# A change to a kernel

A Trainium2 kernel in raw Bass. Each change is traced through the code before it is run; then its result is given, and at the end why.

## The inputs

The reference program's inputs, by name, type and shape:

~~~text
x: float32 [8, 1024, 1024]
ctx_512: float32 [8, 64, 256]
L0_xattn_Wq: float32 [1024, 1024]
L0_xattn_Wkv_expand: float32 [2048, 256]
L0_xattn_Wout: float32 [1024, 1024]
L0_ffn_weight: bfloat16 [1024, 1024]
~~~

## The kernel

This version passes the check below. Parts that the changes do not touch are left out, as marked.

~~~python
from contextlib import ExitStack
import concourse.bass as bass
from concourse import mybir
F32 = mybir.dt.float32
F16 = mybir.dt.float16
BF16 = mybir.dt.bfloat16
U32 = mybir.dt.uint32
ALU = mybir.AluOpType
ACT = mybir.ActivationFunctionType
AX = mybir.AxisListType
ROWS_MAX = bass.bass_isa.ReduceOp.max
P = 128
# ... lines 13 to 16 left out
M_SCALE = 2.0 ** -20
N_SCALE = 2.0 ** -14
XN_SCALE = 2.0 ** 10
P_SCALE = 2.0 ** 14
# ... lines 21 to 26 left out
def xattn_ffn_kernel(nc, x, ctx, Wq, Wkv, Wout, Wffn, out):
    B, S, H = x.shape
    SK, L = ctx.shape[1:]
    NH = H // HD
    NP = NH // 2
    CT = H // P
    LT = L // P
    TB = S // P
    T = B * TB
    KEYS = B * SK
    HALF = 512
    assert SK == HD and NP == CT and KEYS == HALF and TB == 8
    x_rows = x.rearrange("b s h -> (b s) h")
    out_rows = out.rearrange("b s h -> (b s) h")
    with ExitStack() as scope:
        def sb(name, shape, dt):
            return scope.enter_context(nc.sbuf_tensor(name, shape, dt))
        def sem(name):
            return scope.enter_context(nc.semaphore(name))
        x1_dram = nc.dram_tensor("x1_scratch", [T * P, H], F32, kind="Internal").ap()
        kv_dram = nc.dram_tensor("kv_scratch", [2, P, 2 * NP, KEYS], F16, kind="Internal").ap()
        wq_stack = sb("wq_stack", [P, NH, H], F16)
        wo_t = sb("wo_t", [P, 2, NP, H], F16)
        m_buf = sb("m_buf", [P, 2, CT, H], F16)
        n_buf = sb("n_buf", [P, 2, NP, H], F16)
        k_hilo = sb("k_hilo", [P, NH, SK], F16)
        k_lohi = sb("k_lohi", [P, NH, SK], F16)
        v_diag = sb("v_diag", [P, 2, NP, P], F16)
        w8_raw = sb("w8_raw", [P, CT, H], BF16)
# ... lines 56 to 69 stand in the diff
        minus_half = sb("minus_half", [P, T], F32)
        amax4 = sb("amax4", [P, 4], F32)
        wout_sums = sb("wout_sums", [P, CT], F32)
# ... lines 73 to 84 left out
        neg_mean = [sb(f"neg_mean{i}", [P, 1], F32) for i in (0, 1)]
# ... lines 86 to 92 left out
        peak1 = sb("peak1", [P, T], F32)
# ... lines 94 to 96 left out
        ps_s = scope.enter_context(nc.psum_tensor("ps_s", [P, H], F32))
        ps_o = scope.enter_context(nc.psum_tensor("ps_o", [P, H], F32))
        ps_x = scope.enter_context(nc.psum_tensor("ps_x", [P, H], F32))
        ps_p = scope.enter_context(nc.psum_tensor("ps_p", [P, H], F32))
# ... lines 101 to 143 left out
        kv_stored = sem("kv_stored")
        got_k = sem("got_k")
        got_v = sem("got_v")
        got_xa = [sem("got_xa0"), sem("got_xa1")]
        got_xr = [sem("got_xr0"), sem("got_xr1")]
# ... lines 149 to 160 stand in the diff
        p_ready = sem("p_ready")
        o_full = sem("o_full")
        x1_ready = sem("x1_ready")
# ... lines 164 to 173 left out
        dev_ready = sem("dev_ready")
        x1_done = sem("x1_done")
# ... lines 176 to 186 left out
        w8_full = sem("w8_full")
        w8_read = sem("w8_read")
# ... lines 189 to 200 left out
        sum_ready = sem("sum_ready")
        out_stored = [sem(f"out_stored{i}") for i in range(8)]
        wq_flat = wq_stack[:].rearrange("p h c -> p (h c)")
# ... lines 204 to 210 stand in the diff
        v_t, u_t, g_t, a_t = ([flat_n[:, i * 2048:(i + 1) * 2048].bitcast(F32) for i in (k, k + 1)] for k in (0, 2, 4, 6))
        r_t = [tile_space[:, 10, :].bitcast(BF16)[:, i * H:(i + 1) * H] for i in (0, 1)]
        rt_t = [tile_space[:, 11, :].bitcast(BF16)[:, i * H:(i + 1) * H] for i in (0, 1)]
        y_t = [tile_space[:, 12, :].bitcast(BF16)[:, i * H:(i + 1) * H] for i in (0, 1)]
        r_ps = [ps_x[:, 0:HALF].bitcast(BF16), ps_p[:, 0:HALF].bitcast(BF16)]
        y_ps = [ps_s, ps_o]
        slots0 = [ps_s, ps_o, ps_x, ps_p]
        USES0 = 13
# ... lines 219 to 232 stand in the diff
            step(b, 0, 0, b * TB)
            if unroll:
                for tt in range(1, 5):
                    step(b, tt, tt % 2, b * TB + tt)
            else:
                with eng.Fori(0, 2) as j:
                    step(b, 2 * j + 1, 1, b * TB + 2 * j + 1)
                    step(b, 2 * j + 2, 0, b * TB + 2 * j + 2)
            for tt in range(5, TB):
                step(b, tt, tt % 2, b * TB + tt)
        @block.sync
        def _(sp):
# ... lines 245 to 260 left out
            def load_x(to, got, t, e):
                sp.dma_start(to[e], x_rows[bass.ds(t * P, P), :]).then_inc(got[e], 16)
            def load_k(of):
                for to, swap in ((k_hilo, 0), (k_lohi, 1)):
                    for s, rows in enumerate((EVEN, ODD)):
                        for e in range(2):
                            sp.dma_start(to[rows].rearrange("d (j e) k -> d e j k", e=2)[:, e],
# ... lines 268 to 276 left out
                    sp.dma_start(wq_heads(1)[odd_to, pairs, :], src[ODD]).then_inc(wq_moved[i], 16)
            for i in range(4):
                sp.wait_ge(wq_split, i + 1)
# ... lines 280 to 285 stand in the diff
            load_x(xa, got_xa, 1, 1)
            sp.wait_ge(wq_moved[3], 64)
# ... lines 288 to 322 stand in the diff
            batch(sp, B - 1, step, unroll=True)
            sp.wait_ge(x1_ready, T + 1)
# ... lines 325 to 336 stand in the diff
                sp.dma_start(out_rows[bass.ds(t * P, P), :], x2[i]).then_inc(out_stored[i], 16)
            with sp.Fori(0, T // X2 - 1) as q:
                for i in range(X2):
                    store_out(q * X2 + i, i)
                    if i % 2:
                        for k in (i - 1, i):
                            sp.wait_ge(out_stored[k], q * 16 + 16)
                            load_x1((q + 1) * X2 + k, k)
            for i in range(X2):
                store_out(T - X2 + i, i)
            for i in range(X2):
                sp.wait_ge(out_stored[i], 16 * (T // X2))
            sp.wait_ge(kv_stored, 64)
        @block.gpsimd
        def _(pool):
# ... lines 352 to 360 left out
            nc.gpsimd.tensor_copy(ident_bf[:], ident[:]).then_inc(const_made, 1)
# ... lines 362 to 385 left out
            with pool.Fori(0, T // X2) as q:
                for i in range(X2):
                    pool.wait_ge(y_ready, q * X2 + i + 1)
                    nc.gpsimd.tensor_tensor(x2[i], x2[i], y_t[i % 2], ALU.add).then_inc(sum_ready, 1)
        @block.tensor
        def _(pe):
# ... lines 392 to 400 left out
            to = next_slot()
            for lt in range(LT):
                for a in range(KEYS // P):
                    mm = nc.tensor.transpose(to[:, (lt * 4 + a) * P:(lt * 4 + a + 1) * P],
                                             ctx_f[:, a, lt * P:(lt + 1) * P], ident[:])
            mm.then_inc(turned, 1)
            def turn_wkv(q):
                pe.wait_ge(got_wkv[q], 16)
                to = next_slot()
                for lt in range(LT):
                    for a in range(4):
                        mm = nc.tensor.transpose(to[:, (lt * 4 + a) * P:(lt * 4 + a + 1) * P],
                                                 wkv_f[:, 4 * q + a, lt * P:(lt + 1) * P], ident[:])
                mm.then_inc(turned, 1)
            def expand(g2):
                to = next_slot()
                for half in range(2):
                    g = 2 * g2 + half
                    for lt in range(LT):
                        mm = nc.tensor.matmul(to[:, half * HALF:(half + 1) * HALF],
                                              wkv_t[:, lt, g * P:(g + 1) * P], ctx_t[:, lt, :],
                                              start=(lt == 0), stop=(lt == LT - 1))
                mm.then_inc(turned, 1)
            for i in range(2):
                turn_wkv(2 * i)
                turn_wkv(2 * i + 1)
                pe.wait_ge(turned_read, use[0])
# ... lines 428 to 451 stand in the diff
                        for half in range(2):
                            cols = slice(half * HALF, (half + 1) * HALF)
                            mm = nc.tensor.matmul(to[:, cols], left[:, ls, c * P:(c + 1) * P], right[:, rs, c, cols],
                                                  start=(c == 0 and i == 0),
                                                  stop=(c == CT - 1 and i == len(PASSES) - 1))
                    if c == CT - 1:
                        mm.then_inc(full, 1)
                    weave(c + 1)
            def turn(to, tile, full, by=ident):
                for c in range(CT):
                    mm = nc.tensor.transpose(to[:, c * P:(c + 1) * P], tile[:, c * P:(c + 1) * P], by[:])
# ... lines 463 to 511 stand in the diff
                to = (ps_s, ps_o)[j % 2]
                for a in range(CT):
                    mm = nc.tensor.transpose(to[:, a * P:(a + 1) * P], wout_f[:, a, j * P:(j + 1) * P], ident[:])
                mm.then_inc(wt_full, 1)
# ... lines 516 to 522 left out
            for c in range(CT):
                make_m(c, c // 2)
                if c == 1:
# ... lines 526 to 544 stand in the diff
                if not first:
                    pe.wait_ge(rt_ready, t - 1)
                turn(r_ps[e], r_t[e], r_full, ident_bf)
            def linear(t, e, first, between=lambda: None):
# ... lines 549 to 551 left out
                for c in range(CT):
                    for half in range(2):
                        cols = slice(half * HALF, (half + 1) * HALF)
                        mm = nc.tensor.matmul(y_ps[e][:, cols], rt_t[e][:, c * P:(c + 1) * P], w8_t[:, c, cols],
                                              start=(c == 0), stop=(c == CT - 1))
                    if c == CT // 2:
                        between()
                mm.then_inc(y_full, 1)
            pe.wait_ge(w8_read, CT)
# ... lines 561 to 574 left out
        def _(act):
            def copy_out(n, to):
                act.wait_ge(turned, n + 1)
                nc.scalar.activation(to, slots0[n % 4][:].rearrange("p (a k) -> p a k", a=2),
                                     ACT.Copy).then_inc(turned_read, 1)
            def split_wq_hi(i):
                pairs = slice(2 * i, 2 * i + 2)
                nc.scalar.activation(wq_nat_hi[:, pairs, :], wq_f[:, pairs, :], ACT.Copy,
                                     scale=to_f16[:, 0:1]).then_inc(wq_hi, 1)
            def copy_wkv(n, q):
                copy_out(n, wkv_t[:, :, q * HALF:(q + 1) * HALF])
            def copy_kv(n, to, g2):
                copy_out(n, to[:, 2 * g2:2 * g2 + 2, :])
# ... lines 588 to 600 left out
            for i in range(2):
                part = slice(4 * i, 4 * i + 4)
                nc.scalar.activation(k_hi_t[:, part, :], k_f[:, part, :], ACT.Copy, scale=to_f16[:, 1:2]).then_inc(k_hi, 1)
# ... lines 604 to 606 left out
            for a in range(CT):
                if a % 4 == 0:
                    act.wait_ge(got_wout[a // 4], 16)
                if a > 0:
# ... lines 611 to 631 stand in the diff
                else:
                    act.wait_ge(w8_ready, a)
# ... lines 634 to 670 stand in the diff
                                     scale=to_f16[:, 2:3]).then_inc(wt_hi, 1)
            act.wait_ge(scales_made, 3)
            for c in range(CT):
                take_m(c, c // 2)
# ... lines 675 to 685 stand in the diff
            batch(act, B - 1, step, unroll=True)
            copy_w8(CT - 1)
            deviations(T - 1, 1)
            def values(t, i, e, first):
                act.wait_ge(got_x1[i], (t - i) * (16 // X2) + 16)
                if not first:
                    act.wait_ge(g_done, t - 1)
                nc.scalar.activation(u_t[e], x2[i], ACT.Identity, bias=quant_b20[:, bass.ds(t, 1)],
                                     scale=quant_a20[:, bass.ds(t, 1)]).then_inc(u_ready, 1)
                if e == 0 and not is_step(t, 0):
                    if not first:
                        act.wait_ge(a_done, t - 1)
                    nc.scalar.activation(v_t[e], x2[i], ACT.Identity, bias=quant_b[:, bass.ds(t, 1)],
                                         scale=quant_a[:, bass.ds(t, 1)]).then_inc(v_ready, 1)
            def copy_rt(t, e, first):
# ... lines 701 to 703 left out
                nc.scalar.activation(rt_t[e], r_ps[e], ACT.Copy).then_inc(rt_ready, 1)
            def scaled(t, e, first):
# ... lines 706 to 708 left out
                nc.scalar.activation(y_t[e], y_ps[e][:], ACT.Copy, scale=small[:, 8:9]).then_inc(y_ready, 1)
# ... lines 710 to 715 left out
            def step2(t, i, first=False):
                e, ahead = i % 2, (i + 5) % X2
# ... lines 718 to 730 left out
        def _(dve):
# ... lines 732 to 744 left out
            for i in range(4):
                dve.wait_ge(got_wq[i], 16)
                nc.vector.tensor_reduce(small[:, 4 + i:5 + i], wq_f[:, 2 * i:2 * i + 2, :], AX.XY, ALU.max,
# ... lines 748 to 750 left out
            nc.vector.tensor_reduce(amax4[:, 0:1], small[:, 4:8], AX.X, ALU.max).then_inc(amax_rows, 1)
            powers(slice(0, 1), 1)
            def split_wq_lo(i):
                pairs = slice(2 * i, 2 * i + 2)
                dve.wait_ge(wq_hi, i + 1)
                nc.vector.scalar_tensor_tensor(out=wq_nat_lo[i], in0=wq_f[:, pairs, :], scalar=to_f16[:, 0:1],
                                               in1=wq_nat_hi[:, pairs, :], op0=ALU.mult,
                                               op1=ALU.subtract).then_inc(wq_split, 1)
            split_wq_lo(0)
            dve.wait_ge(turned_read, 7)
            nc.vector.tensor_reduce(amax4[:, 1:2], k_f, AX.XY, ALU.max, apply_absolute_value=True).then_inc(amax_rows, 1)
            split_wq_lo(1)
            powers(slice(1, 2), 2)
            then(nc.vector.tensor_scalar(score_scale[:], from_f16[:, 0:1], from_f16[:, 1:2],
                                         1.0 / (M_SCALE * XN_SCALE * HD ** 0.5), ALU.mult, ALU.mult))
            split_wq_lo(2)
            split_wq_lo(3)
            for i in range(2):
                part = slice(4 * i, 4 * i + 4)
                dve.wait_ge(k_hi, i + 1)
                lo = nc.vector.scalar_tensor_tensor(out=k_lo_t[:, part, :], in0=k_f[:, part, :], scalar=to_f16[:, 1:2],
                                                    in1=k_hi_t[:, part, :], op0=ALU.mult, op1=ALU.subtract)
                lo.then_inc((dve_step, k_split)[i], 1)
# ... lines 774 to 789 stand in the diff
                    nc.vector.bn_stats(stats_a[:, half, :], xa[e][:, half * HALF:(half + 1) * HALF]).then_inc(a_stats, 1)
                dve.wait_ge(a_stats, 2 * t + 2)
                nc.vector.memset(wait_carrier[:], 0.0)
                nc.vector.bn_aggr(mv_a[e][:], stats_a[:].rearrange("p a b -> p (a b)")).then_inc(a_aggr, 1)
                dve.wait_ge(a_aggr, t + 1)
                nc.vector.tensor_scalar(veps[e][:], mv_a[e][:, 1:2], LN_EPS, None, ALU.add).then_inc(var_ready, 1)
            def normalise(t, e):
                dve.wait_ge(rstd_ready, t + 1)
                nc.vector.tensor_scalar(xn[e], xa[e], mv_a[e][:, 0:1], rstd[e][:], ALU.subtract,
                                        ALU.mult).then_inc(xn_ready, 1)
# ... lines 800 to 803 left out
            def mask_scores(t):
                dve.wait_ge(s_full, t + 1)
                nc.vector.tensor_tensor(heads(ps_s[:]), heads(ps_s[:]),
                                        causal[:].unsqueeze(1).to_broadcast([P, NH, SK]), ALU.add).then_inc(masked, 1)
            def maxima(t, masks=None):
                if masks is None:
                    dve.wait_ge(s_full, t + 1)
                else:
                    dve.wait_ge(masked, masks)
                nc.vector.tensor_reduce(hmax[:], heads(ps_s[:]), AX.X, ALU.max).then_inc(max_done, 1)
                dve.wait_ge(max_done, t + 1)
                nc.vector.tensor_tensor(heads(sub), heads(ps_s[:]), across(hmax[:]), ALU.subtract).then_inc(s_read, 1)
            def sums(t):
                dve.wait_ge(exp_done, t + 1)
                nc.vector.tensor_reduce(hsum[:], heads(ex), AX.X, ALU.add).then_inc(sum_done, 1)
            def probabilities(t):
# ... lines 820 to 822 left out
                nc.vector.tensor_tensor(heads(pr), heads(ex), across(hinv[:]), ALU.mult).then_inc(p_ready, 1)
            def residual(t, e, stored=True):
                dve.wait_ge(o_full, t + 1)
                dve.wait_ge(got_xr[e], (t - e) * 8 + 16)
                if stored:
                    dve.wait_ge(x1_stored[e], (t - e) * 8)
                nc.vector.scalar_tensor_tensor(out=x1[e], in0=ps_o[:], scalar=out_scale[:], in1=xr[e], op0=ALU.mult,
                                               op1=ALU.add).then_inc(x1_ready, 1)
            def statistics(t, e):
                dve.wait_ge(x1_ready, t + 2)
                for half in range(2):
                    nc.vector.bn_stats(stats_b[:, half, :], x1[e][:, half * HALF:(half + 1) * HALF]).then_inc(b_stats, 1)
                dve.wait_ge(b_stats, 2 * t + 2)
                nc.vector.memset(wait_carrier[:], 0.0)
                nc.vector.bn_aggr(mv_b[:], stats_b[:].rearrange("p a b -> p (a b)")).then_inc(b_aggr, 1)
                dve.wait_ge(b_aggr, t + 1)
# ... lines 839 to 847 stand in the diff
                then(nc.vector.scalar_tensor_tensor(out=s, in0=g, scalar=ROUND_LEAST, in1=v, op0=ALU.max, op1=ALU.add))
                return nc.vector.scalar_tensor_tensor(out=rounded, in0=g, scalar=ROUND_LEAST, in1=s, op0=ALU.max,
                                                      op1=ALU.subtract)
            def quantise_w8(a):
# ... lines 852 to 854 left out
                then(nc.vector.scalar_tensor_tensor(out=s, in0=w, scalar=SPLIT16, in1=w, op0=ALU.mult, op1=ALU.subtract))
                then(nc.vector.scalar_tensor_tensor(out=v, in0=w, scalar=SPLIT16, in1=s, op0=ALU.mult, op1=ALU.subtract))
                then(nc.vector.tensor_scalar(u, v, ROUND_SHIFT, None, ALU.mult))
                if a >= 2:
                    dve.wait_ge(w8_full, a - 1)
                round_e4m3(w8_q[a % 2], v, u, w, s).then_inc(w8_ready, 1)
                dve.wait_ge(w8_ready, a + 1)
# ... lines 862 to 898 stand in the diff
                        mask_scores(t + 1)
# ... lines 900 to 916 stand in the diff
                    nc.vector.tensor_reduce(small[:, 0:1], w8_raw[:], AX.XY, ALU.max,
                                            apply_absolute_value=True).then_inc(w_amax_rows, 1)
                if known and t == 6:
                    dve.wait_ge(w_amax_done, 1)
                    then(nc.vector.tensor_scalar(small[:, 4:5], small[:, 1:2], 1.0 / E4M3_MAX, 1e-12, ALU.mult, ALU.max))
                    nc.vector.reciprocal(small[:, 5:6], small[:, 4:5]).then_inc(w_scale_made, 1)
                if last:
# ... lines 924 to 930 stand in the diff
                nc.vector.scalar_tensor_tensor(out=wo_t[:, 1, j, :], in0=(ps_s, ps_o)[j % 2][:], scalar=to_f16[:, 2:3],
                                               in1=wo_t[:, 0, j, :], op0=ALU.mult, op1=ALU.subtract).then_inc(wt_free, 1)
            dve.wait_ge(wout_sum, CT)
            nc.vector.tensor_reduce(amax4[:, 2:3], wout_sums[:], AX.X, ALU.add).then_inc(amax_rows, 1)
            powers(slice(2, 4), 3)
            then(nc.vector.tensor_scalar(out_scale[:], from_f16[:, 2:3], from_f16[:, 3:4],
                                         1.0 / (N_SCALE * P_SCALE), ALU.mult, ALU.mult))
            for c in range(CT):
                take_m(c, c // 2)
                take_wout(c)
                if c == 2:
# ... lines 942 to 960 stand in the diff
                batch(dve, b, step)
            batch(dve, B - 1, step, unroll=True)
            residual(T - 1, 1)
# ... lines 964 to 970 stand in the diff
            nc.vector.tensor_reduce(small[:, 2:3], quant_a20, AX.X, ALU.max).then_inc(x_amax_rows, 1)
            dve.wait_ge(x_amax_done, 1)
            then(nc.vector.tensor_scalar(small[:, 6:7], small[:, 3:4], 1.0 / E4M3_MAX, 1e-12, ALU.mult, ALU.max))
            then(nc.vector.reciprocal(small[:, 7:8], small[:, 6:7]))
            then(nc.vector.tensor_scalar(quant_a[:], rstd1[:], small[:, 7:8], None, ALU.mult))
            then(nc.vector.scalar_tensor_tensor(out=quant_b[:], in0=mean1[:], scalar=-1.0, in1=quant_a[:], op0=ALU.mult,
                                                op1=ALU.mult))
            nc.vector.tensor_scalar(small[:, 8:9], small[:, 6:7], small[:, 4:5], None, ALU.mult).then_inc(dve_step, 1)
            nc.vector.tensor_scalar(quant_a20, quant_a[:], ROUND_SHIFT, None, ALU.mult).then_inc(dve_step, 1)
            steps[0] += 2
            dve.wait_ge(dve_step, steps[0])
            nc.vector.tensor_scalar(quant_b20, quant_b[:], ROUND_SHIFT, None, ALU.mult).then_inc(quant_ready, 1)
# ... lines 983 to 988 left out
            def value_v(t, i, first=False):
                dve.wait_ge(got_x1[i], (t - i) * (16 // X2) + 16)
                if not first:
                    dve.wait_ge(a_done, t - 1)
                nc.vector.tensor_scalar(v_t[1], x2[i], quant_a[:, bass.ds(t, 1)], quant_b[:, bass.ds(t, 1)], ALU.mult,
                                        ALU.add).then_inc(v_odd, 1)
            def rounded(t, e, first=False):
# ... lines 996 to 998 left out
                nc.vector.scalar_tensor_tensor(out=r_t[e], in0=g_t[e], scalar=ROUND_LEAST, in1=a_t[e], op0=ALU.max,
                                               op1=ALU.subtract).then_inc(r_ready, 1)
# ... lines 1001 to 1021 left out
            nc.vector.tensor_scalar(v_t[0], x2[0], quant_a[:, 0:1], quant_b[:, 0:1], ALU.mult, ALU.add).then_inc(v_ready, 1)
# ... lines 1023 to 1049 left out
~~~

## The check

Each version is built for the chip and then run in the instruction-level simulator with its race detector on. The run must end, and the outputs must be finite and agree with the reference within bounds. A version can fail by a data race, a semaphore race, a deadlock, NaN or inf, wrong values, a read of memory that it has not written, or a refusal by the build. The simulator fills memory that was never written with NaN and refuses most reads of bytes that still belong to an earlier tile.

## Change 1, to the kernel above

~~~diff
--- before.py
+++ after.py
@@ -56,14 +56,21 @@
         tile_space = sb("tile_space", [P, 13, H], F32)
         xa = [tile_space[:, i, :] for i in (0, 1)]
         xr = [tile_space[:, i, :] for i in (2, 3)]
-        xn = [tile_space[:, i, :] for i in (4, 5)]
+        xn = xa
         x1 = [tile_space[:, i, :] for i in (6, 7)]
-        sub = tile_space[:, 8, :]
-        ex = tile_space[:, 9, :]
-        dev = ex
-        pr = tile_space[:, 10, :]
-        xt_buf = tile_space[:, 11, :].bitcast(F16).rearrange("p (s n) -> p s n", s=2)
-        pt_buf = tile_space[:, 12, :].bitcast(F16).rearrange("p (s n) -> p s n", s=2)
+        dev = xr
+        sub = tile_space[:, 9, :]
+        ex = sub
+        pr = sub
+        def halves(i):
+            return tile_space[:, i, :].bitcast(F16).rearrange("p (s n) -> p s n", s=2)
+        def blocks(i):
+            return tile_space[:, i, :].bitcast(F16).rearrange("p (k r) -> p k r", r=P)
+        x_rows2, p_rows2 = halves(4), halves(12)
+        xt_buf = [halves(i) for i in (5, 8)]
+        pt_buf = [halves(i) for i in (10, 11)]
+        xt_blocks = [blocks(i) for i in (5, 8)]
+        pt_blocks = [blocks(i) for i in (10, 11)]
         ident = sb("ident", [P, P], F32)
         ident_bf = sb("ident_bf", [P, P], BF16)
         causal = sb("causal", [P, SK], F32)
@@ -149,12 +156,15 @@
         var_ready = sem("var_ready")
         rstd_ready = sem("rstd_ready")
         xn_ready = sem("xn_ready")
-        x_full = sem("x_full")
         x_hi = sem("x_hi")
-        x_free = sem("x_free")
-        p_full = sem("p_full")
+        x_lo = sem("x_lo")
+        x_turned = sem("x_turned")
         p_hi = sem("p_hi")
-        p_free = sem("p_free")
+        p_lo = sem("p_lo")
+        p_turned = sem("p_turned")
+        grow_full = [sem("grow_full0"), sem("grow_full1")]
+        grow_hi = [sem("grow_hi0"), sem("grow_hi1")]
+        grow_free = [sem("grow_free0"), sem("grow_free1")]
         s_full = sem("s_full")
         s_read = sem("s_read")
         exp_done = sem("exp_done")
@@ -204,7 +214,7 @@
         w_tmp = [wq_flat[:, i * 2048:(i + 1) * 2048].bitcast(F32) for i in range(4)]
         w8_q = [wq_flat[:, 8192 + i * H:8192 + (i + 1) * H].bitcast(BF16) for i in range(2)]
         w8_t = wo_t[:, 0].bitcast(BF16)
-        w8_ps = [ps_p[:, 0:HALF].bitcast(BF16)] * (CT - 2) + [ps_s[:, 0:HALF].bitcast(BF16)] * 2
+        w8_ps = [ps_p[:, 0:HALF].bitcast(BF16), ps_x[:, 0:HALF].bitcast(BF16)]
         X2 = 8
         x2 = [tile_space[:, i, :] for i in range(X2)]
         flat_n = flat(n_buf)
@@ -219,14 +229,9 @@
         def is_step(tt, n):
             return isinstance(tt, int) and tt == n
         QUAD = CT // 2
-        def extra(b, tt):
-            if not isinstance(tt, int):
-                return QUAD
-            return QUAD * ((tt > 0) + (tt > TB - 2 and not is_step(b, B - 1)))
-        def x_uses(b, tt):
-            return b * (TB + CT) + tt + (QUAD + 2 + extra(b, tt))
-        def p_uses(b, tt):
-            return b * (TB + CT) + tt + (QUAD + extra(b, tt))
+        grow_ps = [ps_p, ps_x]
+        def uses(b, grown, c):
+            return b * CT + grown * QUAD + c // 2
         PASSES = ((0, 0), (0, 1), (1, 0))
         block = scope.enter_context(nc.Block())
         def batch(eng, b, step, unroll=False):
@@ -280,6 +285,10 @@
                 move_wq(i)
             sp.wait_ge(k_split, 1)
             load_k(lambda s, e: (k_hi_t, k_lo_t)[s][(EVEN, ODD)[e], :, 0:SK])
+            def turn_x(t, e):
+                sp.dma_start_transpose(xt_blocks[e], x_rows2.rearrange("p s n -> p (s n)")).then_inc(x_turned, 16)
+            def turn_p(t, e):
+                sp.dma_start_transpose(pt_blocks[e], p_rows2.rearrange("p s n -> p (s n)")).then_inc(p_turned, 16)
             sp.wait_ge(wq_moved[1], 64)
             load_x(xa, got_xa, 0, 0)
             sp.wait_ge(wq_moved[2], 64)
@@ -288,35 +297,47 @@
             load_x(xr, got_xr, 0, 0)
             for s, src in enumerate((k_hi_t, k_lo_t)):
                 sp.dma_start(kv_dram[s, :, 0:NP, :], src).then_inc(kv_stored, 16)
-            for t in range(2, 4):
-                sp.wait_ge(xn_ready, t - 1)
-                load_x(xa, got_xa, t, t % 2)
+            sp.wait_ge(x_lo, 1)
+            turn_x(0, 0)
+            load_x(xa, got_xa, 2, 0)
+            sp.wait_ge(kv_stored, 32)
+            sp.wait_ge(x_lo, 2)
+            turn_x(1, 1)
+            load_x(xa, got_xa, 3, 1)
             sp.wait_ge(diag_zeroed, 1)
             sp.wait_ge(v_split, 1)
             load_v(lambda s, rows: (v_hi_t, v_lo_t)[s][rows, :, 0:SK])
             for s, src in enumerate((v_hi_t, v_lo_t)):
                 sp.dma_start(kv_dram[s, :, NP:NG, :], src).then_inc(kv_stored, 16)
+            sp.wait_ge(p_lo, 1)
+            turn_p(0, 0)
             sp.dma_start(w8_raw[:], Wffn.rearrange("(a p) c -> p a c", p=P)).then_inc(got_w8, 16)
-            def next_kv(b):
-                sp.wait_ge(p_full, p_uses(b - 1, 0))
+            def next_k(b):
+                sp.wait_ge(grow_full[1], uses(b - 1, 0, CT - 1) + 1)
                 if isinstance(b, int):
                     sp.wait_ge(kv_stored, 64)
                 load_k(lambda s, e: kv_dram[s, (EVEN, ODD)[e], 0:NP, bass.ds(b * SK, SK)])
-                sp.wait_ge(p_full, p_uses(b - 1, 1))
+            def next_v(b):
+                sp.wait_ge(grow_full[1], uses(b - 1, 1, CT - 1) + 1)
                 load_v(lambda s, rows: kv_dram[s, rows, NP:NG, bass.ds(b * SK, SK)])
             def step(b, tt, e, t):
                 known = isinstance(t, int)
-                if not known or t + 4 < T:
-                    sp.wait_ge(xn_ready, t + 3)
-                    load_x(xa, got_xa, t + 4, e)
                 if not (known and t == 0):
                     sp.wait_ge(x1_ready, t + 1)
-                if not known or t + 1 < T:
-                    load_x(xr, got_xr, t + 1, 1 - e)
-                if not (known and t == 0):
                     sp.dma_start(x1_dram[bass.ds((t - 1) * P, P), :], x1[1 - e]).then_inc(x1_stored[1 - e], 16)
                 if is_step(tt, 0) and not (known and t >= T - TB):
-                    next_kv(b + 1)
+                    next_k(b + 1)
+                if is_step(tt, 1) and not (known and t >= T - TB):
+                    next_v(b + 1)
+                if not known or t + 2 < T:
+                    sp.wait_ge(x_lo, t + 3)
+                    if not known or t + 4 < T:
+                        load_x(xa, got_xa, t + 4, e)
+                    turn_x(t + 2, e)
+                if not known or t + 1 < T:
+                    sp.wait_ge(p_lo, t + 2)
+                    load_x(xr, got_xr, t + 1, 1 - e)
+                    turn_p(t + 1, 1 - e)
             batch(sp, 0, step)
             with sp.Fori(1, B - 1) as b:
                 batch(sp, b, step)
@@ -325,12 +346,12 @@
             sp.dma_start(x1_dram[(T - 1) * P:T * P, :], x1[(T - 1) % 2]).then_inc(x1_stored[(T - 1) % 2], 16)
             def load_x1(t, i):
                 sp.dma_start(x2[i], x1_dram[bass.ds(t * P, P), :]).then_inc(got_x1[i], 16)
-            for t in range(4):
+            for t in range(2):
                 load_x1(t, t)
             for e in range(2):
                 sp.wait_ge(x1_stored[e], 16 * (T // 2))
             sp.wait_ge(x1_done, T)
-            for t in range(4, X2):
+            for t in range(2, X2):
                 load_x1(t, t)
             def store_out(t, i):
                 sp.wait_ge(sum_ready, t + 1)
@@ -428,24 +449,24 @@
                 for g2 in range(4 * i, 4 * i + 4):
                     expand(g2)
             def make_m(ct, n):
-                to, free, full = ((ps_p, p_free, p_full), (ps_x, x_free, x_full))[ct % 2]
+                to = grow_ps[ct % 2]
                 if not is_step(n, 0):
-                    pe.wait_ge(free, n)
+                    pe.wait_ge(grow_free[ct % 2], n)
                 for h in range(NH):
                     cols = to[:, h * SK:(h + 1) * SK]
                     w = wq_stack[:, h, ct * P:(ct + 1) * P]
                     nc.tensor.matmul(cols, w, k_hilo[:, h, :], start=True, stop=False)
                     mm = nc.tensor.matmul(cols, w, k_lohi[:, h, :], start=False, stop=True)
-                mm.then_inc(full, 1)
+                mm.then_inc(grow_full[ct % 2], 1)
             def make_n(j, n):
-                to, free, full = ((ps_x, x_free, x_full), (ps_p, p_free, p_full))[j % 2]
-                pe.wait_ge(free, n)
+                to = grow_ps[j % 2]
+                pe.wait_ge(grow_free[j % 2], n)
                 for i, (vs, ws) in enumerate(PASSES):
                     for half in range(2):
                         cols = slice(half * HALF, (half + 1) * HALF)
                         mm = nc.tensor.matmul(to[:, cols], v_diag[:, vs, j, :], wo_t[:, ws, j, cols],
                                               start=(i == 0), stop=(i == len(PASSES) - 1))
-                mm.then_inc(full, 1)
+                mm.then_inc(grow_full[j % 2], 1)
             def split_product(to, left, right, full, weave=lambda c: None):
                 for c in range(CT):
                     for i, (ls, rs) in enumerate(PASSES):
@@ -463,49 +484,43 @@
                 mm.then_inc(full, 1)
             def turn_w8(a):
                 pe.wait_ge(w8_ready, a + 1)
-                turn(w8_ps[a], w8_q[a % 2], w8_full, ident_bf)
+                if a >= 2:
+                    pe.wait_ge(w8_read, a - 1)
+                turn(w8_ps[a % 2], w8_q[a % 2], w8_full, ident_bf)
             def step(b, tt, e, t):
                 known = isinstance(t, int)
                 last = known and t >= T - TB
-                xb, pb = x_uses(b, tt), p_uses(b, tt)
-                if last and tt >= 2:
-                    pe.wait_ge(w8_read, tt - 1)
-                pe.wait_ge(p_ready, t + 1)
-                pe.wait_ge(p_free, pb)
-                turn(ps_p, pr, p_full)
                 n_here = is_step(tt, 0)
                 if n_here:
                     pe.wait_ge(got_v, 64 * b + 64)
                 if not known or t + 1 < T:
                     m_last = is_step(tt, TB - 1)
-                    pe.wait_ge(x_free, xb - m_last)
+                    if m_last:
+                        for k in range(2):
+                            pe.wait_ge(grow_free[k], uses(b + 1, 0, CT - 2) + (k == 0))
+                    pe.wait_ge(x_turned, 16 * t + 32)
                     pe.wait_ge(s_read, t + 1)
                     def between(c):
                         if n_here and c < CT:
-                            make_n(c, (xb, pb + 1)[c % 2] + c // 2)
+                            make_n(c, uses(b, 1, c))
                         if m_last and c == CT - 1:
-                            pe.wait_ge(x_free, xb)
+                            pe.wait_ge(grow_free[1], uses(b + 1, 0, CT - 1) + 1)
                     between(0)
-                    split_product(ps_s, xt_buf, m_buf, s_full, between)
-                if not known or t + 2 < T:
-                    pe.wait_ge(xn_ready, t + 3)
-                    if n_here:
-                        pe.wait_ge(x_free, xb + QUAD)
-                    turn(ps_x, xn[e], x_full)
-                if known and t == T - 1:
-                    pe.wait_ge(s_read, T)
+                    split_product(ps_s, xt_buf[1 - e], m_buf, s_full, between)
+                if last and tt >= 1:
                     turn_w8(tt - 1)
-                pe.wait_ge(p_free, pb + 1 + QUAD * n_here)
-                if last and 1 <= tt < TB - 1:
-                    turn_w8(tt - 1)
+                if n_here:
+                    for k in range(2):
+                        pe.wait_ge(grow_free[k], uses(b, 1, CT - 1) + 1)
+                pe.wait_ge(p_turned, 16 * t + 16)
                 pe.wait_ge(x1_ready, t + 1)
                 if is_step(tt, TB - 2) and not last:
                     pe.wait_ge(got_k, 128 * b + 256)
                     def next_m(c):
-                        make_m(c - 1, (pb + 1, xb + 1)[(c - 1) % 2] + (c - 1) // 2)
-                    split_product(ps_o, pt_buf, n_buf, o_full, next_m)
+                        make_m(c - 1, uses(b + 1, 0, c - 1))
+                    split_product(ps_o, pt_buf[e], n_buf, o_full, next_m)
                 else:
-                    split_product(ps_o, pt_buf, n_buf, o_full)
+                    split_product(ps_o, pt_buf[e], n_buf, o_full)
             def turn_wout(j):
                 if j >= 2:
                     pe.wait_ge(wt_free, j - 1)
@@ -526,19 +541,14 @@
                     pe.wait_ge(wout_sum, CT)
                 if c >= 1:
                     turn_wout(c)
-            pe.wait_ge(x_free, QUAD)
-            pe.wait_ge(xn_ready, 1)
-            turn(ps_x, xn[0], x_full)
             pe.wait_ge(wt_free, NP - 1)
-            pe.wait_ge(p_free, QUAD)
-            pe.wait_ge(x_free, QUAD + 1)
-            split_product(ps_s, xt_buf, m_buf, s_full)
-            pe.wait_ge(xn_ready, 2)
-            turn(ps_x, xn[1], x_full)
+            for k in range(2):
+                pe.wait_ge(grow_free[k], QUAD)
+            pe.wait_ge(x_turned, 16)
+            split_product(ps_s, xt_buf[0], m_buf, s_full)
             with pe.Fori(0, B - 1) as b:
                 batch(pe, b, step)
             batch(pe, B - 1, step, unroll=True)
-            pe.wait_ge(w8_read, CT - 1)
             turn_w8(CT - 1)
             def turn_r(t, e, first):
                 pe.wait_ge(r_ready, t + 1)
@@ -611,21 +621,30 @@
                     act.wait_ge(wout_sum, a)
                 nc.scalar.activation(ps_o[:], wout_f[:, a, :], ACT.Abs,
                                      accum_out=wout_sums[:, a:a + 1]).then_inc(wout_sum, 1)
-            def take_hi(to, slot, full, n, scale, done):
-                act.wait_ge(full, n)
-                nc.scalar.activation(to, slot[:], ACT.Copy, scale=scale).then_inc(done, 1)
             def take_n(c, n):
-                slot, full, done = ((ps_x, x_full, x_hi), (ps_p, p_full, p_hi))[c % 2]
-                take_hi(n_buf[:, 0, c, :], slot, full, n + 1, N_SCALE, done)
+                act.wait_ge(grow_full[c % 2], n + 1)
+                nc.scalar.activation(n_buf[:, 0, c, :], grow_ps[c % 2][:], ACT.Copy,
+                                     scale=N_SCALE).then_inc(grow_hi[c % 2], 1)
             def take_m(c, n):
-                slot, full, done = ((ps_p, p_full, p_hi), (ps_x, x_full, x_hi))[c % 2]
-                take_hi(m_buf[:, 0, c, :], slot, full, n + 1, M_SCALE, done)
+                act.wait_ge(grow_full[c % 2], n + 1)
+                nc.scalar.activation(m_buf[:, 0, c, :], grow_ps[c % 2][:], ACT.Copy,
+                                     scale=M_SCALE).then_inc(grow_hi[c % 2], 1)
+            def x_high(t, e):
+                act.wait_ge(xn_ready, t + 1)
+                if not is_step(t, 0):
+                    act.wait_ge(x_turned, 16 * t)
+                nc.scalar.activation(x_rows2[:, 0, :], xn[e], ACT.Copy, scale=XN_SCALE).then_inc(x_hi, 1)
+            def p_high(t):
+                act.wait_ge(p_ready, t + 1)
+                if not is_step(t, 0):
+                    act.wait_ge(p_turned, 16 * t)
+                nc.scalar.activation(p_rows2[:, 0, :], pr, ACT.Copy, scale=P_SCALE).then_inc(p_hi, 1)
             def exponentials(t):
                 act.wait_ge(s_read, t + 1)
                 nc.scalar.activation(ex, sub, ACT.Exp, scale=score_scale[:]).then_inc(exp_done, 1)
             def deviations(t, e):
                 act.wait_ge(mean_ready, t + 1)
-                nc.scalar.activation(dev, x1[e], ACT.Abs, bias=neg_mean[e][:]).then_inc(dev_ready, 1)
+                nc.scalar.activation(dev[e], x1[e], ACT.Abs, bias=neg_mean[e][:]).then_inc(dev_ready, 1)
             def quotients(a):
                 if a == 0:
                     act.wait_ge(w_scale_made, 1)
@@ -634,37 +653,43 @@
                 nc.scalar.activation(w_tmp[0], w8_raw[:, a, :], ACT.Copy, scale=small[:, 5:6]).then_inc(w_quot, 1)
             def copy_w8(a):
                 act.wait_ge(w8_full, a + 1)
-                nc.scalar.activation(w8_t[:, :, a * P:(a + 1) * P], w8_ps[a].rearrange("p (c o) -> p c o", c=CT),
+                nc.scalar.activation(w8_t[:, :, a * P:(a + 1) * P], w8_ps[a % 2].rearrange("p (c o) -> p c o", c=CT),
                                      ACT.Copy).then_inc(w8_read, 1)
             def step(b, tt, e, t):
                 known = isinstance(t, int)
                 last = known and t >= T - TB
-                xb, pb = x_uses(b, tt), p_uses(b, tt)
-                take_hi(pt_buf[:, 0, :], ps_p, p_full, pb + 1, P_SCALE, p_hi)
-                grown = 0
-                grow_n = lambda c: take_n(c, (xb, pb + 1)[c % 2] + c // 2)
+                grow_n = lambda c: take_n(c, uses(b, 1, c))
                 if is_step(tt, 0):
-                    grown = QUAD
                     if known and t == 0:
                         act.wait_ge(kv_stored, 64)
-                    for c in range(3):
+                    for c in range(2):
                         grow_n(c)
                 if not (known and t == 0):
                     deviations(t - 1, 1 - e)
+                if is_step(tt, 0):
+                    for c in range(2, 4):
+                        grow_n(c)
                 if last:
                     quotients(tt)
+                if not known or t + 2 < T:
+                    x_high(t + 2, e)
                 if is_step(tt, 0):
-                    for c in range(3, CT):
+                    for c in range(4, CT):
                         grow_n(c)
-                if not known or t + 2 < T:
-                    take_hi(xt_buf[:, 0, :], ps_x, x_full, xb + grown + 1, XN_SCALE, x_hi)
                 if last and tt >= 1:
                     copy_w8(tt - 1)
                 if not known or t + 1 < T:
                     exponentials(t + 1)
-                if is_step(tt, TB - 2) and not last:
-                    for c in range(CT):
-                        take_m(c, (pb + 1, xb + 1)[c % 2] + c // 2)
+                grow = is_step(tt, TB - 2) and not last
+                grow_m = lambda c: take_m(c, uses(b + 1, 0, c))
+                if grow:
+                    grow_m(0)
+                    grow_m(1)
+                if not known or t + 1 < T:
+                    p_high(t + 1)
+                if grow:
+                    for c in range(2, CT):
+                        grow_m(c)
             def take_wout(j):
                 act.wait_ge(wt_full, j + 1)
                 nc.scalar.activation(wo_t[:, 0, j, :], (ps_s, ps_o)[j % 2][:], ACT.Copy,
@@ -675,11 +700,12 @@
                 if c % 2 == 0:
                     act.wait_ge(wq_moved[c // 2], 64)
                 take_wout(c)
-            act.wait_ge(kv_stored, 32)
-            take_hi(xt_buf[:, 0, :], ps_x, x_full, QUAD + 1, XN_SCALE, x_hi)
+                if c == 4:
+                    x_high(0, 0)
+            x_high(1, 1)
             nc.scalar.activation(v_hi_t, v_f, ACT.Copy, scale=to_f16[:, 3:4]).then_inc(v_hi, 1)
-            take_hi(xt_buf[:, 0, :], ps_x, x_full, QUAD + 2, XN_SCALE, x_hi)
             exponentials(0)
+            p_high(0)
             batch(act, 0, step)
             with act.Fori(1, B - 1) as b:
                 batch(act, b, step)
@@ -774,16 +800,24 @@
             steps[0] += 1
             dve.wait_ge(turned_read, USES0)
             then(nc.vector.tensor_reduce(amax4[:, 3:4], v_f, AX.XY, ALU.max, apply_absolute_value=True))
-            def take_lo(to, hi, slot, n, scale, hi_done, free):
-                dve.wait_ge(hi_done, n)
-                nc.vector.scalar_tensor_tensor(out=to, in0=slot[:], scalar=scale, in1=hi, op0=ALU.mult,
-                                               op1=ALU.subtract).then_inc(free, 1)
             def take_n(c, n):
-                slot, done, free = ((ps_x, x_hi, x_free), (ps_p, p_hi, p_free))[c % 2]
-                take_lo(n_buf[:, 1, c, :], n_buf[:, 0, c, :], slot, n + 1, N_SCALE, done, free)
+                dve.wait_ge(grow_hi[c % 2], n + 1)
+                nc.vector.scalar_tensor_tensor(out=n_buf[:, 1, c, :], in0=grow_ps[c % 2][:], scalar=N_SCALE,
+                                               in1=n_buf[:, 0, c, :], op0=ALU.mult,
+                                               op1=ALU.subtract).then_inc(grow_free[c % 2], 1)
             def take_m(c, n):
-                slot, done, free = ((ps_p, p_hi, p_free), (ps_x, x_hi, x_free))[c % 2]
-                take_lo(m_buf[:, 1, c, :], m_buf[:, 0, c, :], slot, n + 1, M_SCALE, done, free)
+                dve.wait_ge(grow_hi[c % 2], n + 1)
+                nc.vector.scalar_tensor_tensor(out=m_buf[:, 1, c, :], in0=grow_ps[c % 2][:], scalar=M_SCALE,
+                                               in1=m_buf[:, 0, c, :], op0=ALU.mult,
+                                               op1=ALU.subtract).then_inc(grow_free[c % 2], 1)
+            def x_low(t, e):
+                dve.wait_ge(x_hi, t + 1)
+                nc.vector.scalar_tensor_tensor(out=x_rows2[:, 1, :], in0=xn[e], scalar=XN_SCALE, in1=x_rows2[:, 0, :],
+                                               op0=ALU.mult, op1=ALU.subtract).then_inc(x_lo, 1)
+            def p_low(t):
+                dve.wait_ge(p_hi, t + 1)
+                nc.vector.scalar_tensor_tensor(out=p_rows2[:, 1, :], in0=pr, scalar=P_SCALE, in1=p_rows2[:, 0, :],
+                                               op0=ALU.mult, op1=ALU.subtract).then_inc(p_lo, 1)
             def variance(t, e):
                 dve.wait_ge(got_xa[e], (t - e) * 8 + 16)
                 for half in range(2):
@@ -839,9 +873,9 @@
                 nc.vector.tensor_scalar(neg_mean[e][:], mv_b[:, 0:1], -1.0, None, ALU.mult).then_inc(mean_ready, 1)
                 nc.vector.tensor_copy(mean1[:, bass.ds(t, 1)], mv_b[:, 0:1]).then_inc(kept, 1)
                 nc.vector.tensor_scalar(var1[:, bass.ds(t, 1)], mv_b[:, 1:2], LN_EPS, None, ALU.add).then_inc(kept, 1)
-            def peak(t):
+            def peak(t, e):
                 dve.wait_ge(dev_ready, t + 1)
-                nc.vector.tensor_reduce(peak1[:, bass.ds(t, 1)], dev, AX.X, ALU.max).then_inc(x1_done, 1)
+                nc.vector.tensor_reduce(peak1[:, bass.ds(t, 1)], dev[e], AX.X, ALU.max).then_inc(x1_done, 1)
             def round_e4m3(rounded, v, u, g, s):
                 then(nc.vector.tensor_scalar(g.bitcast(U32), u.bitcast(U32), EXPONENT_BITS, HALF_BIT,
                                              ALU.bitwise_and, ALU.bitwise_or))
@@ -862,37 +896,34 @@
             def step(b, tt, e, t):
                 known = isinstance(t, int)
                 last = known and t >= T - TB
-                xb, pb = x_uses(b, tt), p_uses(b, tt)
-                if known and t == T - 1:
-                    residual(t - 1, 1 - e)
-                take_lo(pt_buf[:, 1, :], pt_buf[:, 0, :], ps_p, pb + 1, P_SCALE, p_hi, p_free)
-                norm = not known or t + 3 < T
-                grown = 0
-                grow_n = lambda c: take_n(c, (xb, pb + 1)[c % 2] + c // 2)
-                grow_m = lambda c: take_m(c, (pb + 1, xb + 1)[c % 2] + c // 2)
-                if is_step(tt, 0):
-                    grown = QUAD
+                ahead = not known or t + 2 < T
+                here = is_step(tt, 0)
+                grow_n = lambda c: take_n(c, uses(b, 1, c))
+                grow_m = lambda c: take_m(c, uses(b + 1, 0, c))
+                if not (known and t == 0):
+                    residual(t - 1, 1 - e, stored=not (known and t < 3))
+                if here:
                     grow_n(0)
-                if not (known and t in (0, T - 1)):
-                    residual(t - 1, 1 - e, stored=not (known and t < 3))
-                if is_step(tt, 0):
-                    grow_n(1)
                 if not (known and t == 0):
                     statistics(t - 1, 1 - e)
-                if is_step(tt, 0):
+                if here:
+                    grow_n(1)
+                if ahead:
+                    variance(t + 2, e)
+                if here:
                     grow_n(2)
-                if norm:
-                    variance(t + 3, 1 - e)
-                if is_step(tt, 0):
+                if not (known and t == 0):
+                    peak(t - 1, 1 - e)
+                if ahead:
+                    normalise(t + 2, e)
+                if here:
                     grow_n(3)
-                if not (known and t == 0):
-                    peak(t - 1)
-                if norm:
-                    normalise(t + 3, 1 - e)
-                if is_step(tt, 0):
+                if ahead:
+                    x_low(t + 2, e)
+                if here:
                     for c in range(4, CT):
                         grow_n(c)
-                if last and tt == TB - 2:
+                if last and tt < TB - 1:
                     quantise_w8(tt)
                 if not known or t + 1 < T:
                     if is_step(tt, TB - 1):
@@ -900,17 +931,18 @@
                         maxima(t + 1, masks=b + 2)
                     else:
                         maxima(t + 1)
-                if not known or t + 2 < T:
-                    take_lo(xt_buf[:, 1, :], xt_buf[:, 0, :], ps_x, xb + grown + 1, XN_SCALE, x_hi, x_free)
+                    sums(t + 1)
                 grow = is_step(tt, TB - 2) and not last
-                if not known or t + 1 < T:
-                    sums(t + 1)
                 if grow:
                     grow_m(0)
                 if not known or t + 1 < T:
                     probabilities(t + 1)
                 if grow:
-                    for c in range(1, CT):
+                    grow_m(1)
+                if not known or t + 1 < T:
+                    p_low(t + 1)
+                if grow:
+                    for c in range(2, CT):
                         grow_m(c)
                 if known and t == 3:
                     dve.wait_ge(got_w8, 16)
@@ -924,7 +956,7 @@
                     if tt == 1:
                         dve.wait_ge(kept, 2 * (T - TB))
                         nc.vector.tensor_copy(small[:, 15:16], mv_b[:, 0:1]).then_inc(var1_ready, 1)
-                    if tt != TB - 2:
+                    if tt == TB - 1:
                         quantise_w8(tt)
             def take_wout(j):
                 dve.wait_ge(wt_hi, j + 1)
@@ -942,19 +974,20 @@
                     variance(0, 0)
                 if c == 3:
                     normalise(0, 0)
-            take_lo(xt_buf[:, 1, :], xt_buf[:, 0, :], ps_x, QUAD + 1, XN_SCALE, x_hi, x_free)
+                if c == 5:
+                    x_low(0, 0)
             variance(1, 1)
             normalise(1, 1)
+            x_low(1, 1)
             dve.wait_ge(v_hi, 1)
             nc.vector.scalar_tensor_tensor(out=v_lo_t, in0=v_f, scalar=to_f16[:, 3:4], in1=v_hi_t, op0=ALU.mult,
                                            op1=ALU.subtract).then_inc(v_split, 1)
-            variance(2, 0)
+            dve.wait_ge(kv_stored, 32)
             mask_scores(0)
             maxima(0, masks=1)
-            take_lo(xt_buf[:, 1, :], xt_buf[:, 0, :], ps_x, QUAD + 2, XN_SCALE, x_hi, x_free)
-            normalise(2, 0)
             sums(0)
             probabilities(0)
+            p_low(0)
             nc.vector.memset(wait_carrier[:], 0.0).then_inc(x1_ready, 1)
             batch(dve, 0, step, unroll=True)
             with dve.Fori(1, B - 1) as b:
@@ -964,7 +997,7 @@
             statistics(T - 1, 1)
             dve.wait_ge(kept, 2 * T)
             nc.vector.tensor_copy(small[:, 15:16], mv_b[:, 0:1]).then_inc(var1_ready, 1)
-            peak(T - 1)
+            peak(T - 1, 1)
             dve.wait_ge(rstd1_ready, 2)
             dve.wait_ge(x1_done, T)
             then(nc.vector.tensor_tensor(quant_a20, peak1[:], rstd1[:], ALU.mult))
~~~

### Trace

1. Hunks in order.
   - Slots: `xn = xa` (0, 1), `dev = xr` (2, 3), `x_rows2` 4, `xt_buf` 5 and 8, `sub = ex = pr` 9, `pt_buf` 10 and 11, `p_rows2` 12.
   - Semaphores: `x_full/x_free/p_full/p_free` go; `x_lo`, `x_turned`, `p_lo`, `p_turned` and the `grow_*` pairs arrive.
   - `w8_ps` becomes `ps_p`/`ps_x`; `uses` replaces `x_uses`/`p_uses`.
   - SP: `turn_x`/`turn_p` DMA transposes, load waits, `next_k`/`next_v`, `load_x1` split 2/6.
   - PE: fp32 `turn` of xn and pr removed; new waits.
   - ACT: `x_high`, `p_high`, new order.
   - DVE: `x_low`, `p_low`, `variance(t + 2)`, `peak(t, e)`, new `quantise_w8` place.

2. Is the transpose legal and of the right layout? The source is fp16 [128, 2048] in SBUF and the target is [128, 16, 128] fp16 in SBUF. The Trainium skill (DMA: Bandwidth & Descriptors) asks for HWDGE, 2-byte data, an SBUF destination and a partition count that is a multiple of 16; all hold. Block k = s·8 + c sits at elements k·128, which is `left[:, ls, c * P:(c + 1) * P]`. Its partition p is column c·128 + p, as the contraction needs. All transposes issue from SP, so that page's warning about two transposing streams does not apply.

3. Can one count of `x_turned` be met by two transposes? `x_high(t)` waits `x_turned, 16 * t` before writing rows, and `turn_x(t)` waits `x_lo, t + 1`, which follows `x_hi`. For t=1, ACT waits 16, so transpose 0 has landed before transpose 1 can issue. At t=63 ACT waits 1008. One is in flight at a time. `p_turned` works the same way. `x_low` overwrites half 1 only after `x_hi`, so after the previous transpose has read it.

4. Is `xt_buf` overwritten while PE reads it? SP step t writes `xt_buf[e]` for t+2 after `x_lo, t + 3`. On DVE, `x_low(t+2)` follows `maxima(t)` of the previous step, which waited `s_full, t + 1`, the product that read `xt_buf[e]`. At t=0 `maxima(0)` precedes the batch. PE reads `xt_buf[1 - e]` after `16 * t + 32`: 32 at t=0, transpose 1 in slot 8. For `pt_buf[1 - e]`, `p_low(t+1)` follows `residual(t-1)`, which waited `o_full, t`. Both are ordered.

5. `xn = xa`: `load_x(xa, got_xa, t + 4, e)` now waits `x_lo, t + 3`. That is `x_low(t+2)`, the last reader of `xa[e]`, itself after `x_hi`. At setup, load 2 waits `x_lo, 1` and load 3 waits `x_lo, 2`. The DVE reads back its own normalised values only after `x_hi`, whose ACT producer waited `xn_ready`, so the same-engine read is semaphore-ordered.

6. `dev = xr`: can a load of xr overtake `peak`? `deviations(t-1)` writes `xr[1-e]` after `mean_ready`, hence after `residual(t-1)` read it. SP loads xr t+1 into the same slot after `p_lo, t + 2`. In DVE step t, `peak(t - 1, 1 - e)` stands before `p_low(t + 1)`. The skill calls the VectorE queue strict FIFO, so once `p_low` has raised `p_lo` the peak's reads are over. Step 0 loads xr 1 into slot 3 with no earlier dev.

7. `sub = ex = pr` in slot 9: `maxima(t+1)` overwrites it after `p_low(t)`, which waited `p_hi, t + 1`, so the ACT reader has finished too. `exponentials` waits `s_read`; `sums` waits `exp_done`; `p_high` waits `p_ready`. In-place elementwise operations use equal addresses. Scaled x stays below 32·1024 and p reaches at most 16384, inside fp16.

8. Growth counts. `uses(b, grown, c)` is 8b + 4·grown + c//2 per bank pair. Setup m's use 0..3, n's of b=0 use 4..7, m's of b=1 use 8..11. `make_n(2)` waits `grow_free[0]` of 5, the release of n0. At tt=7, PE waits (b+1)·8+4 on bank pair 0 and +3 on pair 1, then +4 at `c == CT - 1` before reading m 7. The n wait before the o product is 8b+8 on both. For b=6 the m's run 56..59 and the last n's 60..63. All agree.

9. Are m and n overwritten early? `take_m` follows `exponentials(t+1)` on ACT, which needs the tt=7 score product complete. `take_n` waits a PE increment after the previous o product, and matmuls complete in order. `next_v` waits 8b+8 on `grow_full[1]`, after all make_n; `next_k` waits 8b+4, after make_m 7.

10. Is there a cycle at tt=0? ACT runs n0, n1, deviations, n2, n3, `x_high`, n4..7. DVE runs residual, n0, statistics, n1, variance, n2, peak, normalise, n3, `x_low`, n4..7. n2 needs only DVE's n0 and n3 needs n1; peak needs deviations after n1. No cycle closes. At tt=6, ACT runs exp, m0, m1, `p_high`; DVE runs sums, m0, probabilities, m1, `p_low`; PE's m2 needs m0. This also drains.

11. SP order in step t: `x1_ready, t + 1` needs xr t-1, loaded in step t-2, and the store of x1 t-3, also in step t-2. Then `x_lo` needs transpose t+1 from step t-1, and `p_lo` needs transpose t from step t-1. Nothing waits on a later SP instruction.

12. w8 path: `turn_w8(tt - 1)` for tt=1 uses `ps_p` after step 0's full grow waits. `turn_w8(7)` waits `w8_read, 6`, meaning copy 5 has released `ps_x`. `quantise_w8(7)` waits `w8_full, 6`, turned at tt=6. `quotients(tt)` waits `w8_ready, tt`, posted in the previous DVE step. PE then waits `w8_read, CT` before the r tiles.

13. Setup aliases. The places of `k_hi_t`, `k_lo_t` and `v_f` are in lines left out. Slot 8 is transposed into after `kv_stored, 32`, slot 9 is written after DVE's same wait, and slots 10 to 12 follow from it. V stores issue only after SP passed 32, so they cannot supply DVE's count. Slot 5 is written before that wait; the printed lines do not show whether a K tile lies there. The Pool order for `rstd_ready` is also left out; variance still comes in ascending t.

14. Tail: `load_x1` of 0 and 1 fills slots 0 and 1, last read by `x_low(63)` before `x1_ready, T + 1`. Slots 2 to 7 wait for both `x1_stored` totals and `x1_done, T`, so dev, x1 and the transpose buffers are finished. `r_t`, `rt_t` and `y_t` in 10 to 12 come after `o_full, T`.

15. Weighing: no printed line yields a race, a cycle or a wrong layout. The riskiest new access is the xr load over dev, closed by `sp.wait_ge(p_lo, t + 2)` after `peak(t - 1, 1 - e)`. The residual risk is the unseen alias of slots 5 and 8 at setup and the unseen Pool order. The forecast is a pass.

Verdict before the run: it passes the check (chance of passing: 77 in 100).

### Result

The version deadlocked.

~~~text
DeadlockException: Deadlock detected!
simulate(): machine quiescent with 10 timeline(s) still parked — deadlock:
  The program has branches, so an instruction said to be still to come may never run.
  Core 0: PE is stuck at I-5978 (FusedRegOps, just before kernel.py:467): got_v (Sem135) is 64 and must be >= 128. Everything found on this core that adds to it has run; SP I-112 (DMACopy, kernel.py:277) is the last in program order.
  Core 0: PL is stuck at I-774 (TensorTensor, kernel.py:389): var_ready (Sem140) is 10 and must be >= 11. DVE I-4743 (TensorScalarPtr, kernel.py:829) would add 1, but comes 20 instructions after I-4697, where DVE is stuck; 11 more instructions would add to it.
  Core 0: DVE is stuck at I-4697 (TensorScalarPtr, kernel.py:805): grow_hi0 (Sem151) is 12 and must be >= 13. ACT I-3630 (Activation, kernel.py:626) would add 1, but ACT is stuck at it; 11 more instructions would add to it.
  Core 0: ACT is stuck at I-3630 (Activation, kernel.py:626): grow_full0 (Sem149) is 12 and must be >= 13. PE I-1340 (Matmult, kernel.py:467) adds 1 on each pass of its loop, and PE is stuck in that loop at I-5
~~~

## Trying a fix

PE stands before `make_n` of batch 1, where `pe.wait_ge(got_v, 64 * b + 64)` asks for 128; `got_v` is 64, and all its adders found have run. ACT and DVE wait for the same product: `uses(1, 1, 0)` is 12, hence 13 in `grow_full0` and `grow_hi0`. The Pool waits for a variance behind that DVE wait. ACT's line is cut.
`batch(sp, 0, step)` and the `Fori` batches pass `2 * j + 1` for step 1. `is_step(tt, 1)` needs an int, so it is false there; batch B - 1 is excluded. Thus `next_v` is never emitted. The change moved the V load behind that test.
A repair that keeps the `is_step` guard and the batches as they are needs a step that every batch unrolls: 0, 5, 6 or 7. Step 5 follows `make_n` and precedes the next batch. Other printed tests use such steps or unrolled batches.

~~~diff
--- before.py
+++ after.py
@@ -328,5 +328,5 @@
                 if is_step(tt, 0) and not (known and t >= T - TB):
                     next_k(b + 1)
-                if is_step(tt, 1) and not (known and t >= T - TB):
+                if is_step(tt, 5) and not (known and t >= T - TB):
                     next_v(b + 1)
                 if not known or t + 2 < T:
~~~

Step 5 has an integer `tt` in every batch, so each batch but the last emits one V load and `got_v` gains 64. The wait for 8b + 8 in `grow_full[1]` is met in PE step 0, which needs nothing from SP step 5, and it protects `v_diag` from being overwritten early. The main risk is a fault in later batches or in the w8 tail, which the deadlock hid; the printed counts there agree, so a pass is likely. Chance of passing: 84 in 100.

The patched version passed the check.

The pass confirms that an integer step restores the missing V loads and that no second fault stops the check; the patched version was not run on a chip. The patch cures the fault and keeps the split of `next_kv`. It gives up issuing the V load during steps 1 to 4. Step 0, after `turn_x(t + 2, e)`, looks like an earlier place to mend, but no run tested it.

## Why change 1 failed

The deciding rule is in the printed code: `is_step` requires `isinstance(tt, int)`, and inside `eng.Fori(0, 2)` tt is a loop expression, so an action guarded by steps 1 to 4 is emitted only in an unrolled batch. Before the change, `next_kv` stood under `is_step(tt, 0)`, which `batch` always emits with a plain integer. A chip would hang too, since no instruction supplies the missing increments (not run).

The trace in hindsight. Step 9 was wrong in what it took for granted. It wrote "`next_v` waits 8b+8 on `grow_full[1]`", which is the right number for a call that is never made. Step 11 walked SP without evaluating the guard `is_step(tt, 1)`, and step 10 searched tt=0 for cycles without counting `got_v`, so both missed a wait with no supplier.

The printed `batch` loop, `is_step` and `batch(sp, 0, step)` without `unroll` were enough to find it. Setting the V loads that are really emitted against PE's `64 * b + 64` would have shown one load where the second batch needs two.

Step 15 weighed only a race, a cycle or a wrong layout. A wait with no supplier is none of these, so its forecast of a pass was wrong, and its list of residual risks left out the fault that the printed lines show. The slot 5 worry in step 13 was not a named fault, and the patched version passes with those lines unchanged.

To carry over. When a change moves an action under a test on a step index that is true only for a Python integer, check whether the loop driver emits that index statically in every batch that needs the action, then count the increments against the consumer's wait in each batch; here the second batch is the first to come up short.
